# A change to a kernel

A Trainium2 kernel in raw Bass. Each change is traced through the code before it is run; then its result is given, and at the end why.

## The reference

~~~python
import numpy as np
import jax
import jax.numpy as jnp
def _softmax(x, axis=-1):
    return jax.nn.softmax(x, axis=axis)
def _gelu(x):
    return jax.nn.gelu(x, approximate=True)
def _silu(x):
    return jax.nn.silu(x)
def _sigmoid(x):
    return jax.nn.sigmoid(x)
def _layernorm(x, axis=-1, eps=1e-05):
    m = jnp.mean(x, axis=axis, keepdims=True)
    v = jnp.var(x, axis=axis, keepdims=True)
    return (x - m) / jnp.sqrt(v + eps)
def _scatter_add(tgt, idx, src, axis=0):
    return tgt.at[idx].add(src)
def _segment_sum(src, seg, n):
    return jax.ops.segment_sum(src, seg, n)
kernel_name = 'mk_adj_resnorm_d1_adj_r2_d9d0b1'
def setup_inputs(seed: int=0):
    np.random.seed(seed)
    _w = jnp.asarray
    def _rec_inputs():
        import jax
        import jax.numpy as jnp
        _gk = jax.random.key(seed)
        x = -0.0005207 + 1.001 * jax.random.normal(jax.random.fold_in(_gk, 1), (8192, 128), jnp.float32)
        _a = jax.random.bernoulli(jax.random.fold_in(_gk, 2), 0.000488281, (8192, 8192))
        _a = jnp.logical_or(_a, jnp.swapaxes(_a, -1, -2))
        _a = jnp.logical_or(_a, jnp.eye(8192, dtype=bool))
        _af = _a.astype(jnp.float32)
        adj = _af
        return (x, adj)
    x, adj = _rec_inputs()
    def _L0_gnn_setup():
        import jax, jax.numpy as jnp
        import numpy as np
        NEG_INF = -9000000000000000.0
        NEG_SLOPE = 0.2
        key = jax.random.key(seed)
        k1, k2, k3, k4 = jax.random.split(key, 4)
        N, d_in, d_out = (4096, 128, 128)
        x = jax.random.normal(k1, (N, d_in), dtype=jnp.float32)
        adj = jax.random.randint(k2, (N, N), 0, 2).astype(jnp.float32)
        W = jax.random.normal(k3, (d_in, d_out), dtype=jnp.float32) * (1.0 / np.sqrt(d_in))
        a = jax.random.normal(k4, (2 * d_out,), dtype=jnp.float32) * (1.0 / np.sqrt(2 * d_out))
        return {'x': x, 'adj': adj, 'W': W, 'a': a}
    _L0_gnn_all = _L0_gnn_setup()
    _L0_gnn_in = {k: v for k, v in _L0_gnn_all.items() if k in ('W', 'a')}
    del _L0_gnn_all
    return {'x': x, 'adj': adj, 'L0_gnn_W': _L0_gnn_in['W'], 'L0_gnn_a': _L0_gnn_in['a']}
def reference(x, adj, L0_gnn_W, L0_gnn_a):
    import jax
    import jax.numpy as jnp
    def _L0_gnn_ref(x, adj, W, a):
        import jax, jax.numpy as jnp
        import numpy as np
        NEG_INF = -9000000000000000.0
        NEG_SLOPE = 0.2
        d_out = W.shape[1]
        Wh = x @ W
        e_src = Wh @ a[:d_out]
        e_dst = Wh @ a[d_out:]
        e = jax.nn.leaky_relu(e_src[:, None] + e_dst[None, :], NEG_SLOPE)
        N = Wh.shape[0]
        mask = (adj > 0) | jnp.eye(N, dtype=bool)
        e = jnp.where(mask, e, NEG_INF)
        alpha = jax.nn.softmax(e, axis=1)
        h = alpha @ Wh
        return h
    x = _layernorm(x + _L0_gnn_ref(x, adj, L0_gnn_W, L0_gnn_a), axis=-1)
    return x
_drawn_inputs = setup_inputs
def setup_inputs(seed=0):
    import zlib
    import numpy as np
    out = dict(_drawn_inputs(seed))
    spreads = {}
    factors = {}
    for name, (base, spread) in spreads.items():
        noise = np.random.default_rng([zlib.crc32(name.encode()), seed]).standard_normal(out[name].shape)
        drawn = base * np.exp(spread * noise) if base else spread * noise
        out[name] = jnp.asarray(drawn.astype(out[name].dtype))
    for name, factor in factors.items():
        out[name] = (out[name] * factor).astype(out[name].dtype)
    return out
~~~

## The kernel

This version passes the check below. Parts that the changes do not touch are left out, as marked.

~~~python
import concourse.bass as bass
from concourse import mybir
from contextlib import ExitStack
def gat_resnorm_kernel(nc: bass.Bass, x_dram: bass.AP, adj_dram: bass.AP, w_dram: bass.AP, a_dram: bass.AP,
                       out_dram: bass.AP):
    fp32 = mybir.dt.float32
    i32 = mybir.dt.int32
    u32 = mybir.dt.uint32
    u8 = mybir.dt.uint8
    ALU = mybir.AluOpType
    ACT = mybir.ActivationFunctionType
    AX = mybir.AxisListType
    P = 128
    N, D = x_dram.shape
    SLOPE = 0.2
    EPS = 1e-5
    RT = N // P
    Q = 4
    H = 2
    S = P // Q
    K = 4
    TB = H * K
    BR = TB * P
    NB = N // BR
    GR = K * P
    LU = 2
    UNITS = H // LU
    NG = N // GR
    NC = NB
    CQ = BR // Q
    DS = D
    FD = D - 1
    AR = 4
    MB = 3
    MT = 2
    PR = 10
    TR = 2
    XT = 4
    WB = 2
    NX = RT // K
    FIRST = 5
    SPREAD = 2
    MARGIN = 8.0
    HALVES = 4
    LAST = 8
    HALF = GR // 2
    RANGE = 40.0
    TINY = 1e-30
    LOW = -1e30
    MASK_SCALE = 2.0 ** -23
# ... lines 51 to 57 left out
    def quadrant(b):
        return slice(b * S, (b + 1) * S)
    ctx = ExitStack()
    with ctx:
        def sb(name, shape, dt):
            return ctx.enter_context(nc.sbuf_tensor(name, shape, dt))
        def sem(name):
            return ctx.enter_context(nc.semaphore(name))
# ... lines 66 to 68 left out
        rho = sb("rho", [P, 2, GR], fp32)
        whv = sb("whv", [P, RT, DS], fp32)
        pt = sb("pt", [P, PR, GR], fp32)
        x_sb = sb("x_sb", [P, NG, K, D], fp32)
        ht = sb("ht", [P, GR], fp32)
        y = sb("y", [P, K, D], fp32)
        o_sb = sb("o_sb", [P, K, D], fp32)
        eye = sb("eye", [P, K, P], u32)
        ident = sb("ident", [P, P], fp32)
        turn = sb("turn", [P, D + 1], fp32)
        w_sb = sb("w_sb", [P, D], fp32)
        w_ext = sb("w_ext", [P, D + 1], fp32)
        a_row = sb("a_row", [P, 2, D], fp32)
        wa_prod = sb("wa_prod", [P, 2, D], fp32)
        w_mid = sb("w_mid", [P, 1], fp32)
        st = sb("st", [P, 2, RT], fp32)
        q = sb("q", [P, RT], fp32)
        above = sb("above", [P, RT], fp32)
        rho_col = sb("rho_col", [P, P], fp32)
        rho_rows = sb("rho_rows", [RT, P], fp32)
        tmax_p = sb("tmax_p", [P, 1], fp32)
        tmax = sb("tmax", [P, 1], fp32)
        top = sb("top", [P, 1], fp32)
        ends = sb("ends", [P, 2], fp32)
        off = sb("off", [P, 2], fp32)
        off_p = sb("off_p", [P, 1], fp32)
        off_all = sb("off_all", [P, 1], fp32)
        wide = sb("wide", [P, 1], i32)
        shift8 = sb("shift8", [P, 1], fp32)
        shift2 = sb("shift2", [P, 1], fp32)
        den = sb("den", [P, K], fp32)
        rden = sb("rden", [P, K], fp32)
        stats = sb("stats", [P, K, 6], fp32)
        mv = sb("mv", [P, K, 2], fp32)
        eps_sb = sb("eps_sb", [P, 1], fp32)
        std = sb("std", [P, K], fp32)
        rstd = sb("rstd", [P, K], fp32)
        shift = sb("shift", [P, K], fp32)
        diag = sb("diag", [P, RT], fp32)
        t_next = sb("t_next", [P, K], fp32)
# ... lines 109 to 121 left out
        w_std = sb("w_std", [P, 2], fp32)
        xt = [ht[:, :], y.rearrange("p k d -> p (k d)"), o_sb.rearrange("p k d -> p (k d)"), rho[:, 1, :]]
        x_rows_sb = x_sb.rearrange("p (n h) k d -> p n (h k) d", h=H)
        row_slots = N // (K * Q * CQ)
        e_row = adj_sb[:, 0:row_slots, :, :].rearrange("p s m c -> p (s m c)")
# ... lines 127 to 130 left out
        acc = [ctx.enter_context(nc.psum_tensor(f"acc{p}", [P, GR], fp32)) for p in range(2)]
        turned = ctx.enter_context(nc.psum_tensor("turned", [P, 2, GR], fp32))
        proj = ctx.enter_context(nc.psum_tensor("proj", [P, 4, GR], fp32))
        turned_tiles = turned.rearrange("p b (u c) -> p b u c", u=2)
        tr = [proj[:, k, :] for k in range(TR)]
        wh_steps = [t.rearrange("p b (w c) -> p (b w) c", w=WB) for t in (proj[:, 2:4, :], turned[:, :, :])]
        wh_ps = [t.rearrange("p (w c) -> p w c", w=WB)[:, :, 0:D + 1]
                 for t in (proj[:, 2, :], proj[:, 3, :], turned[:, 0, :], turned[:, 1, :])]
        WH = len(wh_ps)
# ... lines 140 to 145 left out
        rho_dram = nc.dram_tensor("rho_dram", (RT, P), fp32, kind="Internal").ap()
        x_in = [sem(f"x_in{t}") for t in range(2)]
        x_pair_in = [sem(f"x_pair_in{u}") for u in range(NX // 2)]
        x_pool_in = [sem(f"x_pool_in{u}") for u in range(NX // 2)]
        w_in = sem("w_in")
        a_in = sem("a_in")
        adj_in = [sem(f"adj_in{k}") for k in range(AR)]
        adj_half_in = [sem(f"adj_half_in{l}") for l in range(LU)]
        zeroed = sem("zeroed")
        ident_ready = sem("ident_ready")
        eye_zeroed = sem("eye_zeroed")
        eye_ready = sem("eye_ready")
        turn_ready = sem("turn_ready")
        consts_ready = sem("consts_ready")
        wmid_step = sem("wmid_step")
        wext_ready = sem("wext_ready")
        xt_psum = sem("xt_psum")
        xt_ready = sem("xt_ready")
        wh_psum = sem("wh_psum")
        wh_taken = sem("wh_taken")
        scores_ready = sem("scores_ready")
        tmaxp_ready = sem("tmaxp_ready")
# ... lines 168 to 187 left out
        mask_half_ready = sem("mask_half_ready")
        mask_ready = sem("mask_ready")
        mask_t_ready = sem("mask_t_ready")
        diag_ready = sem("diag_ready")
        pt_ready = sem("pt_ready")
        pt_used = sem("pt_used")
        half_summed = sem("half_summed")
        ht_ready = sem("ht_ready")
        turned_ready = sem("turned_ready")
        den_ready = sem("den_ready")
        rden_ready = sem("rden_ready")
        y_ready = sem("y_ready")
        stats_ready = sem("stats_ready")
        var_ready = sem("var_ready")
        std_ready = sem("std_ready")
        inv_ready = sem("inv_ready")
        rstd_ready = sem("rstd_ready")
        o_ready = sem("o_ready")
        o_out = sem("o_out")
# ... lines 207 to 228 left out
        SLOTS = NG * NC
        MASKS = SLOTS * UNITS
        TILES = NG * RT
        O_ALL = 16 * Q * (NG - 1)
        O_LAST = 16 * Q * 2
        LOOK = 2
        PARTS = NG + 1
        def tiles_of(p):
            if p < NG - 1:
                return range(K)
            return range((p - NG + 1) * K // 2, (p - NG + 2) * K // 2)
        def span_of(p):
            return slice(tiles_of(p)[0], tiles_of(p)[-1] + 1)
        def group_of(p):
            return min(p, NG - 1)
        def load_x(queue, t, b):
            queue.dma_start(x_sb[quadrant(b), t, :, :].rearrange("p k d -> p (k d)"),
                            x_rows[t // H, t % H, b]).then_inc(x_in[t], 16)
        def load_x_pair(queue, u, b, landed):
            queue.dma_start(x_sb[quadrant(b), 2 * u:2 * u + 2, :, :].rearrange("p h k d -> p h (k d)"),
                            x_pairs[2 * u // H, 2 * u % H // 2, b]).then_inc(landed, 16)
        def wait_x(engine, t):
            if t < 2:
                engine.wait_ge(x_in[t], 16 * Q)
            else:
                engine.wait_ge(x_pair_in[t // 2], 16 * 2)
                engine.wait_ge(x_pool_in[t // 2], 16 * 2)
        def adj_piece(s, b, first, count):
            n, h, c = s // NC // H, s // NC % H, s % NC
            return adj_rows[n, h, :, :, c * BR + b * CQ + first:c * BR + b * CQ + first + count]
        def load_adj(queue, s, b):
            queue.dma_start(adj_sb[quadrant(b), s % AR, :, :], adj_piece(s, b, 0, CQ)).then_inc(adj_in[s % AR], 16)
        def load_adj_half(queue, l, b):
            queue.dma_start(adj_sb[quadrant(b), 0, :, l * P:(l + 1) * P], adj_piece(0, b, l * P, P)
                            ).then_inc(adj_half_in[l], 16)
        def store_last(queue, p, b):
            columns = slice((p - NG + 1) * HALF, (p - NG + 2) * HALF)
            queue.dma_start(out_rows[NB - 1, H - 1, b, :, columns],
                            o_sb[quadrant(b), :, :].rearrange("p k d -> p (k d)")[:, columns]).then_inc(o_last, 16)
# ... lines 268 to 329 left out
        def _(pool):
            nc.gpsimd.memset(ident[:, :], 0.0).then_inc(zeroed, 1)
            pool.wait_ge(zeroed, 1)
            nc.gpsimd.affine_select(out=ident[:, :], in_=ident[:, :], compare_op=ALU.not_equal, fill=1.0, base=0,
# ... lines 334 to 345 left out
            def spread_rho(g):
                if g >= 2:
                    pool.wait_ge(pt_ready, (g - 1) * RT)
                pool.dma_start(rho[:, g % 2, :],
                               rho_dram[g * K:(g + 1) * K, :].rearrange("a i -> (a i)").unsqueeze(0)
                               .broadcast_to([P, GR])).then_inc(rho_in[g % 2], 16)
            def store(g):
                pool.wait_ge(o_ready, g + 1)
                for b in range(Q):
                    pool.dma_start(out_rows[g // H, g % H, b],
                                   o_sb[quadrant(b), :, :].rearrange("p k d -> p (k d)")).then_inc(o_out, 16)
# ... lines 357 to 362 left out
        def _(act):
# ... lines 364 to 368 left out
            def load_next(s, quadrants=range(2, Q)):
                if s < SLOTS:
                    if s >= AR:
                        act.wait_ge(mask_ready, (s - AR + 1) * UNITS)
                    for b in quadrants:
                        load_adj(nc.scalar, s, b)
            def mask(m):
                act.wait_ge(adj_in[m % AR], 16 * Q * (m // AR + (m % AR > 0)))
                if m >= MB:
                    act.wait_ge(mask_t_ready, (m - MB + 1) * LU)
                bits = adj_sb[:, m % AR, :, :].bitcast(i32).rearrange("p m (l w) -> p m l w", l=LU)
                words = mask_sb[:, m % MB, :, :].rearrange("p l (m w) -> p m l w", w=P)
                nc.scalar.activation(words, bits, ACT.Relu, scale=MASK_SCALE).then_inc(mask_ready, 1)
            def mask_half(w):
                m, l = w // LU, w % LU
                if m == 0:
                    act.wait_ge(adj_half_in[l], 16 * Q)
                else:
                    act.wait_ge(adj_in[m % AR], 16 * Q)
                if m >= MB:
                    act.wait_ge(mask_t_ready, (m - MB + 1) * LU)
                bits = adj_sb[:, m % AR, :, l * P:(l + 1) * P].bitcast(i32)
                words = mask_sb[:, m % MB, l, :].rearrange("p (m w) -> p m w", w=P)
                nc.scalar.activation(words, bits, ACT.Relu, scale=MASK_SCALE
                                     ).then_inc(mask_half_ready if l == 0 else mask_ready, 1)
            def copy_x(t):
                act.wait_ge(xt_psum, t + 1)
                if t >= XT:
                    act.wait_ge(wh_psum, t - XT + 1)
                nc.scalar.copy(xt[t % XT], tr[t % TR]).then_inc(xt_ready, 1)
            def scores(t):
                act.wait_ge(scores_ready, t + 1)
                act.wait_ge(shift_ready, 1)
                tiles = slice(t * K, (t + 1) * K)
                nc.scalar.activation(whv[:, tiles, FD], st[:, 0, tiles], ACT.Exp, bias=shift2[:, :],
                                     scale=SLOPE).then_inc(v_ready, 1)
                nc.scalar.activation(q[:, tiles], st[:, 0, tiles], ACT.Exp, bias=shift8[:, :],
                                     scale=1.0 - SLOPE).then_inc(q_ready, 1)
            copy_x(0)
            copy_x(1)
# ... lines 409 to 414 left out
            act.wait_ge(row_ready, 1)
            nc.scalar.activation(rho[:, 0, :], rho[:, 0, :], ACT.Exp, scale=-(1.0 - SLOPE)).then_inc(rho_first, 1)
            mask_half(0)
            scores(1)
# ... lines 419 to 434 left out
            def take_sums(g):
                act.wait_ge(pt_used, (g + 1) * RT)
                if g > 0:
                    act.wait_ge(turned_ready, g)
                nc.scalar.copy(ht[:, :], acc[g % 2][:, :]).then_inc(ht_ready, 1)
            def take_last_sums(half):
                if half == 0:
                    act.wait_ge(turned_ready, NG - 1)
                    act.wait_ge(half_summed, 1)
                else:
                    act.wait_ge(pt_used, TILES)
                columns = slice(half * HALF, (half + 1) * HALF)
                nc.scalar.copy(ht[:, columns], last_ps[half][:, columns]).then_inc(ht_ready, 1)
            def std_of(p):
                act.wait_ge(var_ready, p + 1)
                nc.scalar.activation(std[:, span_of(p)], mv[:, span_of(p), 1], ACT.Sqrt,
                                     bias=eps_sb[:, :]).then_inc(std_ready, 1)
            def normalise(p, tiles):
                act.wait_ge(rstd_ready, min(p + 1, NG))
                if p > 0:
                    act.wait_ge(o_out, 16 * Q * group_of(p))
                for a in tiles:
                    last = nc.scalar.activation(o_sb[:, a, :], y[:, a, :], ACT.Identity, bias=shift[:, a:a + 1],
                                                scale=rstd[:, a:a + 1])
                last.then_inc(o_ready, 1)
            for m in range(HALVES, MASKS):
                mask(m)
                load_next(m + AR - 1)
                g, c = m // NC, m % NC
                if m == HALVES:
                    act.wait_ge(above_ready, 1)
                    act.wait_ge(consts_ready, 1)
                    nc.scalar.activation(rho_col[:, 0:RT], above[:, :], ACT.Exp,
                                         scale=-(1.0 - SLOPE)).then_inc(rhocol_ready, 1)
                elif g > 0 and c == 3:
                    take_sums(g - 1)
                elif g > 0 and c == 4:
                    std_of(g - 1)
                elif g > 0 and c == 6:
                    normalise(g - 1, range(K))
                elif g == LOOK and c == 7:
                    act.wait_ge(wide_ready, 1)
                    is_wide = act.value_load(wide[0:1, 0:1], min_val=0, max_val=1)
            take_last_sums(0)
            std_of(NG - 1)
            take_last_sums(1)
            std_of(NG)
# ... lines 482 to 485 left out
            with act.If(is_wide > 0):
                with act.Fori(0, RT) as r:
                    act.wait_ge(w_scores, r + 1)
                    nc.scalar.activation(e_row, e_row, ACT.Exp, bias=w_max[:, 2:3], accum_out=w_den[:, 0:1])
                    nc.scalar.activation(w_exp[:, :], w_self[:, 1:2], ACT.Exp, bias=w_max[:, 2:3]).then_inc(w_nums, 1)
                    for k in range(RT):
                        act.wait_ge(w_tr, r * RT + (k + 1))
# ... lines 493 to 497 left out
                    act.wait_ge(w_var_ready, r + 1)
                    nc.scalar.activation(w_std[:, 0:1], w_var[:, :], ACT.Sqrt, scale=1.0 / D,
                                         bias=eps_sb[:, :]).then_inc(w_std_ready, 1)
        @block.vector
        def _(dve):
            nc.vector.memset(rho_col[:, RT:P], 0.0)
            nc.vector.memset(eps_sb[:, :], EPS).then_inc(consts_ready, 1)
            dve.wait_ge(w_in, 16)
            nc.vector.reduce_sum(w_mid[:, :], w_sb[:, :], AX.X).then_inc(wmid_step, 1)
            dve.wait_ge(wmid_step, 1)
            nc.vector.tensor_scalar(w_mid[:, :], w_mid[:, :], 1.0 / D, None, ALU.mult).then_inc(wmid_step, 1)
            dve.wait_ge(wmid_step, 2)
            nc.vector.tensor_scalar(w_ext[:, 0:FD], w_sb[:, 0:FD], w_mid[:, :], None,
                                    ALU.subtract).then_inc(wext_ready, 1)
            dve.wait_ge(a_in, 16)
            for k in range(2):
                nc.vector.tensor_tensor_reduce(out=wa_prod[:, k, :], in0=w_sb[:, :], in1=a_row[:, 1 - k, :], scale=1.0,
                                               scalar=0.0, op0=ALU.mult, op1=ALU.add,
                                               accum_out=w_ext[:, FD + k:FD + k + 1]).then_inc(wext_ready, 1)
            dve.wait_ge(eye_zeroed, 1)
            dve.wait_ge(ident_ready, 1)
            for k in range(K):
                last = nc.vector.tensor_copy(eye_bytes[:, k, :, k], ident[:, :])
            last.then_inc(eye_ready, 1)
            nc.vector.tensor_copy(turn[:, 0:FD], ident[:, 0:FD])
            nc.vector.tensor_scalar(turn[:, FD:D], ident[:, FD:D], 1.0, None, ALU.subtract)
            nc.vector.tensor_copy(turn[:, D:D + 1], ident[:, FD:D]).then_inc(turn_ready, 1)
            def keep_scores(t):
                dve.wait_ge(wh_psum, t + 1)
                nc.vector.tensor_copy(st[:, :, t * K:(t + 1) * K].rearrange("p c k -> p k c"),
                                      wh_steps[t % 2][:, :, FD:FD + 2]).then_inc(scores_ready, 1)
            def take_projection(t):
                tiles = slice(t * K, (t + 1) * K)
                dve.wait_ge(v_ready, t + 1)
                nc.vector.tensor_tensor(whv[:, tiles, 0:FD], wh_steps[t % 2][:, :, 0:FD],
                                        whv[:, tiles, FD:D].broadcast_to([P, K, FD]), ALU.mult).then_inc(wh_taken, 1)
            keep_scores(0)
            dve.wait_ge(scores_ready, 1)
# ... lines 536 to 538 left out
            dve.wait_ge(tmax_ready, 1)
            nc.vector.tensor_scalar(shift2[:, :], tmax[:, :], MARGIN, -SLOPE, ALU.add, ALU.mult)
            nc.vector.tensor_scalar(shift8[:, :], tmax[:, :], MARGIN, -(1.0 - SLOPE), ALU.add, ALU.mult)
            nc.vector.tensor_scalar(top[:, :], tmax[:, :], MARGIN, None, ALU.add).then_inc(shift_ready, 1)
            take_projection(0)
            dve.wait_ge(shift_ready, 1)
            dve.wait_ge(s_psum, 1)
            nc.vector.tensor_scalar(rho[:, 0, :], s_ps, top[:, :], 0.0, ALU.add, ALU.max).then_inc(row_ready, 1)
            keep_scores(1)
            take_projection(1)
            keep_scores(2)
            def scores_of_rows():
                dve.wait_ge(scores_ready, NX)
                nc.vector.tensor_scalar(above[:, :], st[:, 1, :], top[:, :], 0.0,
                                        ALU.add, ALU.max).then_inc(above_ready, 1)
            def span_of_t():
                nc.vector.reduce_max(ends[:, 0:1], st[:, 0, :], AX.X)
                nc.vector.tensor_reduce(ends[:, 1:2], st[:, 0, :], AX.X, ALU.min).then_inc(ends_ready, 1)
                dve.wait_ge(ends_ready, 1)
                nc.vector.tensor_scalar(off[:, 0:1], ends[:, 0:1], top[:, :], RANGE, ALU.subtract, ALU.add)
                nc.vector.tensor_scalar(off[:, 1:2], ends[:, 1:2], top[:, :], -1.0, ALU.subtract, ALU.mult
                                        ).then_inc(off_step, 1)
                dve.wait_ge(off_step, 1)
                nc.vector.reduce_max(off_p[:, :], off[:, :], AX.X).then_inc(offp_ready, 1)
            def transpose_mask(w):
                g, c, h = w // (NC * H), w // H % NC, w % H
                m, l = w // LU, w % LU
                if m < HALVES and l == 0:
                    dve.wait_ge(mask_half_ready, m + 1)
                else:
                    dve.wait_ge(mask_ready, m + 1)
                if w >= MT:
                    dve.wait_ge(pt_ready, (w - MT + 1) * K)
                nc.vector.transpose(mask_t[:, w % MT, :], mask_sb[:, m % MB, l, :].bitcast(u32)
                                    ).then_inc(mask_t_ready, 1)
                if g == c * H + h:
                    dve.wait_ge(mask_t_ready, w + 1)
                    if g == 0:
                        dve.wait_ge(eye_ready, 1)
                    nc.vector.tensor_tensor(mask_t[:, w % MT, :], mask_t[:, w % MT, :],
                                            eye.rearrange("p k i -> p (k i)"), ALU.bitwise_or).then_inc(diag_ready, 1)
            def numerators(n):
                g, t, w, k = n // RT, n % RT, n // K, n % K
                if k == 0:
                    dve.wait_ge(mask_t_ready, w + 1)
                    if g == w // H % NC * H + w % H:
                        dve.wait_ge(diag_ready, g + 1)
                if t == 0:
                    if g == 0:
                        dve.wait_ge(rho_first, 1)
                    else:
                        dve.wait_ge(rho_in[g % 2], 16 * ((g + 1) // 2 if g % 2 else g // 2))
                if g == 0 and k == 0:
                    dve.wait_ge(q_ready, t // K + 1)
                if n >= PR:
                    dve.wait_ge(pt_used, n - PR + 1)
                nc.vector.scalar_tensor_tensor(out=pt[:, n % PR, :], in0=rho[:, g % 2, :], scalar=q[:, t:t + 1],
                                               in1=mask_bytes[w % MT][:, :, k], op0=ALU.max, op1=ALU.min
                                               ).then_inc(pt_ready, 1)
            def clear_denominators(p):
                tiles = tiles_of(p)
                dve.wait_ge(turned_ready, p + 1)
                nc.vector.tensor_scalar(den[:, span_of(p)].rearrange("p (b u) -> p b u", u=2),
                                        turned_tiles[:, tiles[0] // 2:(tiles[-1] + 1) // 2, :, D], TINY, None,
                                        ALU.max).then_inc(den_ready, 1)
            def invert_denominators(p):
                dve.wait_ge(den_ready, p + 1)
                nc.vector.reciprocal(rden[:, span_of(p)], den[:, span_of(p)]).then_inc(rden_ready, 1)
            def add_residual(p):
                g = group_of(p)
                dve.wait_ge(rden_ready, p + 1)
                if p > 0:
                    dve.wait_ge(o_ready, g)
                for a in tiles_of(p):
                    last = nc.vector.scalar_tensor_tensor(out=y[:, a, :], in0=turned_tiles[:, a // 2, a % 2, 0:D],
                                                          scalar=rden[:, a:a + 1], in1=x_sb[:, g, a, :],
                                                          op0=ALU.mult, op1=ALU.add)
                last.then_inc(y_ready, 1)
            def row_stats(p):
                dve.wait_ge(y_ready, p + 1)
                for a in tiles_of(p):
                    last = nc.vector.bn_stats(stats[:, a, :], y[:, a, :])
                last.then_inc(stats_ready, 1)
            def row_variances(p):
                dve.wait_ge(stats_ready, p + 1)
                for a in tiles_of(p):
                    last = nc.vector.bn_aggr(mv[:, a, :], stats[:, a, :])
                last.then_inc(var_ready, 1)
            def invert_std(p):
                dve.wait_ge(std_ready, p + 1)
                nc.vector.reciprocal(rstd[:, span_of(p)], std[:, span_of(p)]).then_inc(inv_ready, 1)
            def shifts(p):
                dve.wait_ge(inv_ready, p + 1)
                dve.wait_ge(var_ready, p + 1)
                nc.vector.scalar_tensor_tensor(out=shift[:, span_of(p)], in0=mv[:, span_of(p), 0], scalar=-1.0,
                                               in1=rstd[:, span_of(p)], op0=ALU.mult, op1=ALU.mult
                                               ).then_inc(rstd_ready, 1)
            transpose_mask(0)
            for n in range(TILES):
                numerators(n)
                if n % K == (0 if n >= RT else 2) and n // K + 1 < SLOTS * H:
                    transpose_mask(n // K + 1)
                g, t = n // RT, n % RT
                if g == 0 and t == 0:
                    take_projection(2)
                    keep_scores(3)
                elif g == 0 and t == 1:
                    take_projection(3)
                    keep_scores(4)
                elif g == 0 and t == 2:
                    take_projection(4)
                    keep_scores(FIRST)
                elif g == 0 and t % SPREAD == 1 and FIRST + (t - 3) // SPREAD < NX:
                    take_projection(FIRST + (t - 3) // SPREAD)
                elif g == 0 and t % SPREAD == 0 and FIRST + (t - 2) // SPREAD < NX:
                    keep_scores(FIRST + (t - 2) // SPREAD)
                elif g == 0 and t == 28:
                    scores_of_rows()
                elif g == 0 and t == 30:
                    span_of_t()
                elif g == 0 and t == 44:
                    dve.wait_ge(rho_t_psum, 1)
                    nc.vector.tensor_copy(rho_rows[:, :], rho_t_ps[0:RT, 0:P]).then_inc(rho_rows_ready, 1)
                elif g == 0 and t == 45:
                    dve.wait_ge(off_spread, 1)
                    nc.vector.reduce_max(off_all[:, :], off_ps, AX.X).then_inc(off_ready, 1)
                elif g == 1 and t == 2:
                    dve.wait_ge(off_ready, 1)
                    nc.vector.tensor_scalar(wide[:, :], off_all[:, :], RANGE, None, ALU.is_ge).then_inc(wide_ready, 1)
                elif g > 0 and t == 20:
                    clear_denominators(g - 1)
                elif g > 0 and t == 21:
                    invert_denominators(g - 1)
                elif g > 0 and t == 22:
                    add_residual(g - 1)
                elif g > 0 and t == 23:
                    row_stats(g - 1)
                elif g > 0 and t == 24:
                    row_variances(g - 1)
                elif g > 0 and t == 34:
                    invert_std(g - 1)
                elif g > 0 and t == 35:
                    shifts(g - 1)
                elif g == LOOK and t == 40:
                    dve.wait_ge(wide_ready, 1)
                    is_wide = dve.value_load(wide[0:1, 0:1], min_val=0, max_val=1)
            for p in range(NG - 1, PARTS):
                clear_denominators(p)
                invert_denominators(p)
                add_residual(p)
                row_stats(p)
                row_variances(p)
                invert_std(p)
                if p < NG:
                    dve.wait_ge(inv_ready, p + 1)
                    dve.wait_ge(o_out, 16 * Q * (NG - 1))
                    for a in tiles_of(p):
                        last = nc.vector.tensor_scalar(o_sb[:, a, :], y[:, a, :], mv[:, a, 0:1], rstd[:, a:a + 1],
                                                       ALU.subtract, ALU.mult)
                    last.then_inc(o_ready, 1)
                else:
                    shifts(p)
            dve.wait_ge(rstd_ready, NG)
            for a in tiles_of(NG)[1:]:
                nc.vector.tensor_scalar(o_sb[:, a, :], y[:, a, :], rstd[:, a:a + 1], shift[:, a:a + 1],
                                        ALU.mult, ALU.add).then_inc(o_ready, 1)
            def wide_tile(n, a):
                own = [0]
                def tied(instruction, least):
                    own[0] += 1
                    instruction.then_inc(w_own, 1)
                    dve.wait_ge(w_own, least + own[0])
# ... lines 711 to 714 left out
                dve.wait_ge(w_in_adj, r * (16 * Q) + 16 * Q)
                tied(nc.vector.tensor_scalar(e_row, e_row, 0.0, LOW, ALU.is_le, ALU.mult), base)
                tied(nc.vector.tensor_tensor(e_row, e_row, t_row, ALU.add), base)
                tied(nc.vector.reduce_max(w_t[:, 0:1], e_row, AX.X), base)
                tied(nc.vector.tensor_tensor(w_t[:, 1:2], w_t[:, 0:1], t_i, ALU.max), base)
                tied(nc.vector.tensor_tensor(w_max[:, 0:1], w_t[:, 1:2], s_i, ALU.add), base)
                tied(nc.vector.scalar_tensor_tensor(out=w_max[:, 1:2], in0=w_max[:, 0:1], scalar=SLOPE,
                                                    in1=w_max[:, 0:1], op0=ALU.mult, op1=ALU.max), base)
                tied(nc.vector.tensor_scalar(w_max[:, 2:3], w_max[:, 1:2], -1.0, None, ALU.mult), base)
                tied(nc.vector.tensor_tensor(w_self[:, 0:1], s_i, t_i, ALU.add), base)
                tied(nc.vector.scalar_tensor_tensor(out=w_self[:, 1:2], in0=w_self[:, 0:1], scalar=SLOPE,
                                                    in1=w_self[:, 0:1], op0=ALU.mult, op1=ALU.max), base)
                tied(nc.vector.tensor_scalar(e_row, e_row, s_i, None, ALU.add), base)
                nc.vector.scalar_tensor_tensor(out=e_row, in0=e_row, scalar=SLOPE, in1=e_row,
                                               op0=ALU.mult, op1=ALU.max).then_inc(w_scores, 1)
                dve.wait_ge(w_nums, r + 1)
                tied(nc.vector.scalar_tensor_tensor(out=w_add[:, :], in0=adj_ii, scalar=0.0, in1=w_exp[:, :],
# ... lines 732 to 735 left out
                nc.vector.scalar_tensor_tensor(out=w_px[:, :], in0=x_i, scalar=w_add[:, :], in1=acc[0][:, 0:D],
                                               op0=ALU.mult, op1=ALU.add).then_inc(w_px_ready, 1)
                dve.wait_ge(w_h, r + 1)
                tied(nc.vector.scalar_tensor_tensor(out=w_y[:, :], in0=acc[1][:, 0:D], scalar=w_den[:, 2:3],
# ... lines 740 to 746 left out
                tied(nc.vector.reciprocal(w_std[:, 1:2], w_std[:, 0:1]), base)
                nc.vector.tensor_scalar(w_o[:, :], w_y[:, :], w_std[:, 1:2], None, ALU.mult).then_inc(w_o_ready, 1)
                dve.wait_ge(w_out, r * (16 * Q) + 16 * Q)
                dve.sem_inc(w_free, 1)
                return own[0]
            W_OWN = 19
# ... lines 753 to 771 left out
        def _(pe):
            def idle_turns(count):
                for _ in range(count):
                    nc.tensor.transpose(wh_ps[WH - 1][:, 0, 0:P], ident[:, :], ident[:, :])
            def transpose_x(t):
                wait_x(pe, t)
                if t >= TR:
                    pe.wait_ge(xt_ready, t - TR + 1)
                for k in range(K):
                    last = nc.tensor.transpose(tr[t % TR][:, k * P:(k + 1) * P], x_sb[:, t, k, :], ident[:, :])
                last.then_inc(xt_psum, 1)
            def project_x(t):
                pe.wait_ge(xt_ready, t + 1)
                if t >= 2:
                    pe.wait_ge(wh_taken, t - 1)
                for k in range(K):
                    last = nc.tensor.matmul(wh_steps[t % 2][:, k, 0:D + 1], xt[t % XT][:, k * P:(k + 1) * P],
                                            w_ext[:, :], start=True, stop=True)
                last.then_inc(wh_psum, 1)
            pe.wait_ge(ident_ready, 1)
            idle_turns(10)
# ... lines 793 to 797 left out
            pe.wait_ge(tmaxp_ready, 1)
            nc.tensor.transpose(tmax_ps, tmax_p[:, :].broadcast_to([P, P]), ident[:, :]).then_inc(tmax_spread, 1)
            nc.tensor.matmul(s_ps, w_ext[:, D:D + 1].broadcast_to([P, P]), xt[0],
                             start=True, stop=True).then_inc(s_psum, 1)
            project_x(1)
            for t in range(2, FIRST):
                transpose_x(t + 1)
                project_x(t)
            def aggregate(n):
# ... lines 807 to 809 left out
                if t == 0 and g == 0:
                    pe.wait_ge(tmax_ready, 1)
                elif t == 0 and g == 1:
                    pe.wait_ge(row_ready, 1)
                elif t == 0:
                    pe.wait_ge(ht_ready, g - 1)
                pe.wait_ge(pt_ready, n + 1)
                nc.tensor.matmul(acc[g % 2][:, :], whv[:, t, 0:D], pt[:, n % PR, :],
                                 start=t == 0, stop=t == RT - 1).then_inc(pt_used, 1)
            def aggregate_half(n, half):
                g, t = n // RT, n % RT
                columns = slice(half * HALF, (half + 1) * HALF)
                if t == 0:
                    pe.wait_ge(ht_ready, g - 1)
                pe.wait_ge(pt_ready, n + 1)
                last = nc.tensor.matmul(last_ps[half][:, columns], whv[:, t, 0:D], pt[:, n % PR, columns],
                                        start=t == 0, stop=t == RT - 1)
                if half == 1:
                    last.then_inc(pt_used, 1)
                elif t == RT - 1:
                    last.then_inc(half_summed, 1)
            def turn_sums(p):
                g = group_of(p)
                if g > 0:
                    pe.wait_ge(y_ready, g)
                else:
                    pe.wait_ge(turn_ready, 1)
                    pe.wait_ge(wh_taken, NX)
                pe.wait_ge(ht_ready, p + 1)
                for a in tiles_of(p):
                    last = nc.tensor.matmul(turned_tiles[:, a // 2, a % 2, 0:D + 1], ht[:, a * P:(a + 1) * P],
                                            turn[:, :], start=True, stop=True)
                last.then_inc(turned_ready, 1)
            for n in range(TILES - LAST):
                if n < TILES - RT:
                    aggregate(n)
                else:
                    aggregate_half(n, 0)
                    aggregate_half(n, 1)
                if n % SPREAD == 1 and FIRST + n // SPREAD < NX:
                    if FIRST + n // SPREAD + 1 < NX:
                        transpose_x(FIRST + n // SPREAD + 1)
                    project_x(FIRST + n // SPREAD)
                elif n == 38:
                    pe.wait_ge(rhocol_ready, 1)
                    nc.tensor.transpose(rho_t_ps[:, 0:P], rho_col[:, :], ident[:, :]).then_inc(rho_t_psum, 1)
                    pe.wait_ge(offp_ready, 1)
                    nc.tensor.transpose(off_ps, off_p[:, :].broadcast_to([P, P]), ident[:, :]
                                        ).then_inc(off_spread, 1)
                elif n // RT > 0 and n % RT == 8:
                    turn_sums(n // RT - 1)
                elif n == LOOK * RT:
                    pe.wait_ge(wide_ready, 1)
                    is_wide = pe.value_load(wide[0:1, 0:1], min_val=0, max_val=1)
# ... lines 864 to 870 left out
            with pe.If(is_wide > 0):
                with pe.Fori(0, NB * H) as c:
                    pe.wait_ge(w_tnext_ready, c + 1)
                    for k in range(K):
                        last = nc.tensor.transpose(wide_ps[:, k * P:(k + 1) * P],
                                                   t_next[:, k:k + 1].broadcast_to([P, P]), ident[:, :])
                    last.then_inc(w_spread, 1)
                pe.wait_ge(w_x_in, 16)
                with pe.Fori(0, RT) as r:
                    pe.wait_ge(w_nums, r + 1)
                    for k in range(RT + 1):
                        if k < RT:
                            if k >= TR:
                                pe.wait_ge(w_copied, r * RT + (k - TR + 1))
                            nc.tensor.transpose(tr[k % TR][:, 0:P], e_row[:, k * P:(k + 1) * P],
                                                ident[:, :]).then_inc(w_tr, 1)
                        if k > 0:
                            pe.wait_ge(w_copied, r * RT + k)
# ... lines 889 to 891 left out
                    pe.wait_ge(w_px_ready, r + 1)
                    nc.tensor.transpose(tr[0][:, 0:P], w_px[:, :], ident[:, :]).then_inc(w_pxt_psum, 1)
                    pe.wait_ge(w_pxt_ready, r + 1)
                    nc.tensor.matmul(acc[1][:, 0:D], w_pxt[:, :], w_sb[:, :],
                                     start=True, stop=True).then_inc(w_h, 1)
_INS = ["x", "adj", "L0_gnn_W", "L0_gnn_a"]
_OUTS = [((8192, 128), "float32")]
def kernel(**inputs):
# ... lines 900 to 905 left out
    for name in _INS:
        a = _np.ascontiguousarray(inputs[name])
        arrays[f"in_{name}_dram"] = a
        args.append(nc.dram_tensor(f"in_{name}_dram", a.shape, _mybir.dt.from_np(a.dtype), kind="ExternalInput").ap())
    for i, (shape, dtype) in enumerate(_OUTS):
        dt = _mybir.dt.from_np(_np.dtype(dtype))
        args.append(nc.dram_tensor(f"out_{i}_dram", shape, dt, kind="ExternalOutput").ap())
# ... lines 913 to 916 left out
~~~

## The check

Each version is built for the chip and then run in the instruction-level simulator with its race detector on. The run must end, and the outputs must be finite and agree with the reference within bounds. A version can fail by a data race, a semaphore race, a deadlock, NaN or inf, wrong values, a read of memory that it has not written, or a refusal by the build. The simulator fills memory that was never written with NaN and refuses most reads of bytes that still belong to an earlier tile. The race detector takes semaphore waits and drains, with what follows from them, as order. Queue order serves between TensorE's matmuls and transposes, except in the row-tile case below; on another engine it does not order a compute instruction's write after an earlier compute instruction's read, whatever the distance. It also counts as data races, when nothing orders them, two engines on one PSUM bank and 32-partition quadrant, reads included; two matmuls from different row tiles of one tiling mode into one bank and quadrant; and two Pool instructions in which different Q7 cores both read or both write the same 16 partitions, the cores being counted from each operand's start partition. A wait on an engine's compute instruction covers its earlier compute instructions. Most reads of SBUF or PSUM bytes last written under another tensor's name are refused, padding included.

## Change 1, to the kernel above

~~~diff
--- before.py
+++ after.py
@@ -75,7 +75,10 @@
         o_sb = sb("o_sb", [P, K, D], fp32)
         eye = sb("eye", [P, K, P], u32)
         ident = sb("ident", [P, P], fp32)
-        turn = sb("turn", [P, D + 1], fp32)
+        x_neg = sb("x_neg", [P, NG, K], fp32)
+        square = sb("square", [P, K, D], fp32)
+        var = sb("var", [P, K], fp32)
+        y_sum = sb("y_sum", [P, K], fp32)
         w_sb = sb("w_sb", [P, D], fp32)
         w_ext = sb("w_ext", [P, D + 1], fp32)
         a_row = sb("a_row", [P, 2, D], fp32)
@@ -96,7 +99,6 @@
         wide = sb("wide", [P, 1], i32)
         shift8 = sb("shift8", [P, 1], fp32)
         shift2 = sb("shift2", [P, 1], fp32)
-        den = sb("den", [P, K], fp32)
         rden = sb("rden", [P, K], fp32)
         stats = sb("stats", [P, K, 6], fp32)
         mv = sb("mv", [P, K, 2], fp32)
@@ -155,7 +157,8 @@
         ident_ready = sem("ident_ready")
         eye_zeroed = sem("eye_zeroed")
         eye_ready = sem("eye_ready")
-        turn_ready = sem("turn_ready")
+        x_neg_ready = sem("x_neg_ready")
+        y_most_ready = sem("y_most_ready")
         consts_ready = sem("consts_ready")
         wmid_step = sem("wmid_step")
         wext_ready = sem("wext_ready")
@@ -194,7 +197,6 @@
         half_summed = sem("half_summed")
         ht_ready = sem("ht_ready")
         turned_ready = sem("turned_ready")
-        den_ready = sem("den_ready")
         rden_ready = sem("rden_ready")
         y_ready = sem("y_ready")
         stats_ready = sem("stats_ready")
@@ -445,10 +447,28 @@
                     act.wait_ge(pt_used, TILES)
                 columns = slice(half * HALF, (half + 1) * HALF)
                 nc.scalar.copy(ht[:, columns], last_ps[half][:, columns]).then_inc(ht_ready, 1)
+            def mean_x(g):
+                if g > 0:
+                    act.wait_ge(x_neg_ready, g)
+                for a in range(K):
+                    last = nc.scalar.activation(square[:, a, :], x_sb[:, g, a, :], ACT.Copy, scale=-1.0 / D,
+                                                accum_out=x_neg[:, g, a:a + 1])
+                last.then_inc(x_neg_ready, 1)
+            def variances(g):
+                act.wait_ge(y_ready, g + 1)
+                act.wait_ge(x_neg_ready, g + 1)
+                for a in range(K):
+                    last = nc.scalar.activation(square[:, a, :], y[:, a, :], ACT.Square, bias=x_neg[:, g, a:a + 1],
+                                                accum_out=var[:, a:a + 1])
+                last.then_inc(var_ready, 1)
             def std_of(p):
                 act.wait_ge(var_ready, p + 1)
-                nc.scalar.activation(std[:, span_of(p)], mv[:, span_of(p), 1], ACT.Sqrt,
-                                     bias=eps_sb[:, :]).then_inc(std_ready, 1)
+                if p < NG - 1:
+                    nc.scalar.activation(std[:, :], var[:, :], ACT.Sqrt, scale=1.0 / D,
+                                         bias=eps_sb[:, :]).then_inc(std_ready, 1)
+                else:
+                    nc.scalar.activation(std[:, span_of(p)], mv[:, span_of(p), 1], ACT.Sqrt,
+                                         bias=eps_sb[:, :]).then_inc(std_ready, 1)
             def normalise(p, tiles):
                 act.wait_ge(rstd_ready, min(p + 1, NG))
                 if p > 0:
@@ -468,7 +488,10 @@
                                          scale=-(1.0 - SLOPE)).then_inc(rhocol_ready, 1)
                 elif g > 0 and c == 3:
                     take_sums(g - 1)
+                elif c == 2:
+                    mean_x(g)
                 elif g > 0 and c == 4:
+                    variances(g - 1)
                     std_of(g - 1)
                 elif g > 0 and c == 6:
                     normalise(g - 1, range(K))
@@ -519,9 +542,6 @@
             for k in range(K):
                 last = nc.vector.tensor_copy(eye_bytes[:, k, :, k], ident[:, :])
             last.then_inc(eye_ready, 1)
-            nc.vector.tensor_copy(turn[:, 0:FD], ident[:, 0:FD])
-            nc.vector.tensor_scalar(turn[:, FD:D], ident[:, FD:D], 1.0, None, ALU.subtract)
-            nc.vector.tensor_copy(turn[:, D:D + 1], ident[:, FD:D]).then_inc(turn_ready, 1)
             def keep_scores(t):
                 dve.wait_ge(wh_psum, t + 1)
                 nc.vector.tensor_copy(st[:, :, t * K:(t + 1) * K].rearrange("p c k -> p k c"),
@@ -595,32 +615,35 @@
                 nc.vector.scalar_tensor_tensor(out=pt[:, n % PR, :], in0=rho[:, g % 2, :], scalar=q[:, t:t + 1],
                                                in1=mask_bytes[w % MT][:, :, k], op0=ALU.max, op1=ALU.min
                                                ).then_inc(pt_ready, 1)
-            def clear_denominators(p):
+            def invert_denominators(p):
                 tiles = tiles_of(p)
                 dve.wait_ge(turned_ready, p + 1)
-                nc.vector.tensor_scalar(den[:, span_of(p)].rearrange("p (b u) -> p b u", u=2),
-                                        turned_tiles[:, tiles[0] // 2:(tiles[-1] + 1) // 2, :, D], TINY, None,
-                                        ALU.max).then_inc(den_ready, 1)
-            def invert_denominators(p):
-                dve.wait_ge(den_ready, p + 1)
-                nc.vector.reciprocal(rden[:, span_of(p)], den[:, span_of(p)]).then_inc(rden_ready, 1)
+                nc.vector.reciprocal(rden[:, span_of(p)].rearrange("p (b u) -> p b u", u=2),
+                                     turned_tiles[:, tiles[0] // 2:(tiles[-1] + 1) // 2, :, FD]).then_inc(rden_ready, 1)
             def add_residual(p):
                 g = group_of(p)
                 dve.wait_ge(rden_ready, p + 1)
                 if p > 0:
                     dve.wait_ge(o_ready, g)
                 for a in tiles_of(p):
-                    last = nc.vector.scalar_tensor_tensor(out=y[:, a, :], in0=turned_tiles[:, a // 2, a % 2, 0:D],
-                                                          scalar=rden[:, a:a + 1], in1=x_sb[:, g, a, :],
-                                                          op0=ALU.mult, op1=ALU.add)
-                last.then_inc(y_ready, 1)
+                    last = nc.vector.scalar_tensor_tensor(out=y[:, a, 0:FD], in0=turned_tiles[:, a // 2, a % 2, 0:FD],
+                                                          scalar=rden[:, a:a + 1], in1=x_sb[:, g, a, 0:FD],
+                                                          op0=ALU.mult, op1=ALU.add, accum_out=y_sum[:, a:a + 1])
+                last.then_inc(y_most_ready, 1)
+            def last_feature(p):
+                g = group_of(p)
+                dve.wait_ge(x_neg_ready, g + 1)
+                dve.wait_ge(y_most_ready, p + 1)
+                nc.vector.scalar_tensor_tensor(out=y[:, span_of(p), FD], in0=x_neg[:, g, span_of(p)], scalar=-float(D),
+                                               in1=y_sum[:, span_of(p)], op0=ALU.mult, op1=ALU.subtract
+                                               ).then_inc(y_ready, 1)
             def row_stats(p):
                 dve.wait_ge(y_ready, p + 1)
                 for a in tiles_of(p):
                     last = nc.vector.bn_stats(stats[:, a, :], y[:, a, :])
                 last.then_inc(stats_ready, 1)
             def row_variances(p):
-                dve.wait_ge(stats_ready, p + 1)
+                dve.wait_ge(stats_ready, p - NG + 2)
                 for a in tiles_of(p):
                     last = nc.vector.bn_aggr(mv[:, a, :], stats[:, a, :])
                 last.then_inc(var_ready, 1)
@@ -629,10 +652,8 @@
                 nc.vector.reciprocal(rstd[:, span_of(p)], std[:, span_of(p)]).then_inc(inv_ready, 1)
             def shifts(p):
                 dve.wait_ge(inv_ready, p + 1)
-                dve.wait_ge(var_ready, p + 1)
-                nc.vector.scalar_tensor_tensor(out=shift[:, span_of(p)], in0=mv[:, span_of(p), 0], scalar=-1.0,
-                                               in1=rstd[:, span_of(p)], op0=ALU.mult, op1=ALU.mult
-                                               ).then_inc(rstd_ready, 1)
+                nc.vector.tensor_tensor(shift[:, span_of(p)], x_neg[:, group_of(p), span_of(p)], rstd[:, span_of(p)],
+                                        ALU.mult).then_inc(rstd_ready, 1)
             transpose_mask(0)
             for n in range(TILES):
                 numerators(n)
@@ -666,26 +687,22 @@
                     dve.wait_ge(off_ready, 1)
                     nc.vector.tensor_scalar(wide[:, :], off_all[:, :], RANGE, None, ALU.is_ge).then_inc(wide_ready, 1)
                 elif g > 0 and t == 20:
-                    clear_denominators(g - 1)
+                    invert_denominators(g - 1)
                 elif g > 0 and t == 21:
-                    invert_denominators(g - 1)
+                    add_residual(g - 1)
                 elif g > 0 and t == 22:
-                    add_residual(g - 1)
-                elif g > 0 and t == 23:
-                    row_stats(g - 1)
-                elif g > 0 and t == 24:
-                    row_variances(g - 1)
-                elif g > 0 and t == 34:
+                    last_feature(g - 1)
+                elif g > 0 and t == 40:
                     invert_std(g - 1)
-                elif g > 0 and t == 35:
+                elif g > 0 and t == 41:
                     shifts(g - 1)
-                elif g == LOOK and t == 40:
+                elif g == LOOK and t == 48:
                     dve.wait_ge(wide_ready, 1)
                     is_wide = dve.value_load(wide[0:1, 0:1], min_val=0, max_val=1)
             for p in range(NG - 1, PARTS):
-                clear_denominators(p)
                 invert_denominators(p)
                 add_residual(p)
+                last_feature(p)
                 row_stats(p)
                 row_variances(p)
                 invert_std(p)
@@ -833,12 +850,10 @@
                 if g > 0:
                     pe.wait_ge(y_ready, g)
                 else:
-                    pe.wait_ge(turn_ready, 1)
                     pe.wait_ge(wh_taken, NX)
                 pe.wait_ge(ht_ready, p + 1)
                 for a in tiles_of(p):
-                    last = nc.tensor.matmul(turned_tiles[:, a // 2, a % 2, 0:D + 1], ht[:, a * P:(a + 1) * P],
-                                            turn[:, :], start=True, stop=True)
+                    last = nc.tensor.transpose(turned_tiles[:, a // 2, a % 2, 0:P], ht[:, a * P:(a + 1) * P], ident[:, :])
                 last.then_inc(turned_ready, 1)
             for n in range(TILES - LAST):
                 if n < TILES - RT:
~~~

### Trace

1. Hunks in order.
- Buffers: `turn` goes; `x_neg` [128,16,4], `square` [128,4,128], `var` and `y_sum` [128,4] come. `den` goes.
- Semaphores: `turn_ready` and `den_ready` go; `x_neg_ready` and `y_most_ready` come.
- ACT: new `mean_x` and `variances`; `std_of` reads `var` for p < NG-1.
- ACT loop: `elif c == 2: mean_x(g)`; `variances(g - 1)` before `std_of` at c == 4.
- DVE setup: the three writes of `turn` are removed.
- DVE: `clear_denominators` is removed; `invert_denominators` reads column FD of `turned`; `add_residual` writes 0:FD and accumulates `y_sum`; `last_feature` is new; `row_variances` waits with `p - NG + 2`; `shifts` uses `x_neg`.
- DVE schedule: slots move to t = 20, 21, 22, 40, 41, 48; the tail gains `last_feature`.
- PE: `turn_sums` uses a transpose with `ident`, and its wait on `turn_ready` is gone.

2. Constants. N = 8192, D = 128, GR = 512, so NG = 16. BR = 8 * 128 = 1024, so NB = NC = 8. UNITS = 2 // 2 = 1, SLOTS = 128, MASKS = 128. RT = 64, PARTS = 17, HALVES = 4.

3. Space. Removed: 516 + 16 bytes per partition. Added: 256 + 2048 + 16 + 16 = 2336. Growth is 1804 bytes; some buffers are in left-out lines, so no total is formed. The semaphore count is unchanged: two out, two in.

4. Is the algebra kept? The old `turn` had identity columns 0..126, a column 127 of minus one in rows 0..126 and zero in row 127, and column 128 selecting row 127, the denominator. A plain transpose leaves the denominator in column FD = 127, which `turned_tiles[..., FD]` reads. The last feature must be x[127] minus the sum of the first 127 centred values. `y_sum` is the sum of y[0:127], and `x_neg * -128` is the sum of all x. Their difference is x[127] minus the sum of centred h. The row mean is then mean(x), so `bias=x_neg` centres the squares, `scale=1.0 / D` in `Sqrt` gives the variance, and `shift = x_neg * rstd` is right. The values agree.

5. New operands. `nc.tensor.transpose` writes fp32 128 columns at 256-column offsets within two banks, each inside one bank. `reciprocal` reads PSUM in fp32 on VectorE, one tensor input. `add_residual` has one PSUM tensor and one SBUF tensor. `last_feature` has two SBUF inputs, both starting at partition 0. ACT writes `square` in SBUF. Each fits the engine's access.

6. Who increments `x_neg_ready`? The only increment is `last.then_inc(x_neg_ready, 1)` in `mean_x`. Its waiters are `mean_x(g)` for g > 0 with value g, `variances(g)` with g + 1, and `last_feature(p)` with g + 1. The first call therefore has to be `mean_x(0)`.

7. Run the ACT loop by hand. It is `for m in range(HALVES, MASKS)`, so m starts at 4.
- m = 4: g = 0, c = 4; the branch `m == HALVES` is taken.
- m = 5, 6, 7: g = 0, c = 5, 6, 7; no branch applies.
- m = 8, 9: g = 1, c = 0, 1; no branch.
- m = 10: g = 1, c = 2; `mean_x(1)` is called.
The trip with g = 0 and c = 2 would be m = 2, which this loop does not contain. Masks 0 to 3 are handled before it by `mask_half`.

8. Could another place call `mean_x(0)`? `mean_x` is introduced by this change, and the diff adds just one call, inside the loop. The left-out ACT lines before the definition and after the loop are not altered by any hunk: the line offset entering the ACT hunk is +3 -1 +1 -1 = +2, matching 445 to 447. Nothing in unchanged text can use a name that did not exist. No call with g = 0 exists.

9. Consequence at m = 10. `mean_x(1)` executes `act.wait_ge(x_neg_ready, g)` with g = 1. The semaphore is 0, and the only instruction that raises it stands after this wait on the same queue. ACT stops for ever.

10. How far do the others go? ACT has issued `mask(10)` before the branch. `take_sums(0)` is at m = 11 and is not reached, so `ht_ready` stays 0. PE reaches n = 72, where `turn_sums(0)` waits for `ht_ready >= 1`, and stops. DVE runs on until its waits on later masks, `pt_used` or, at g = 1, t = 20, `turned_ready >= 1` hold it. No path returns an increment of `x_neg_ready`.

11. Anything failing before that point? Up to m = 10 the changed execution consists only of the missing writes of `turn`. Its removed signal had one printed waiter, `turn_sums(0)`, and `ident` is covered there by PE's earlier `pe.wait_ge(ident_ready, 1)`. `eye_ready` still follows the last eye copy. `square`, `x_neg`, `var` and `y_sum` have not yet been touched, so no unwritten read or new race arises early.

12. Remaining counts, had the run continued. `stats_ready` is raised only for p = 15 and 16, and `p - NG + 2` gives 1 and 2. `var_ready` would get 15 from ACT and then 16 and 17 from DVE, matching `std_of`. `rden_ready`, `y_most_ready` and `y_ready` rise once per p, and the waits of p + 1 match. `shifts` drops its `var_ready` wait, but `inv_ready` follows `std_ready`, which follows ACT's variances and their `x_neg_ready` wait for p < 15; for p = 16, `last_feature` supplies the latter. These do not alter the finding.

13. Weighing. The left-out parts of `aggregate`, `kernel` and `wide_tile` do not bear on this cycle. The stall at m = 10 happens on every schedule, because the first call is `mean_x(1)` and it waits for a count only `mean_x(0)` could supply. The arithmetic looks sound but would not be reached. The forecast is a hang.

Verdict before the run: it deadlocks (chance of passing: 2 in 100).

### Result

The version deadlocked.

~~~text
DeadlockException: Deadlock detected!
simulate(): machine quiescent with 49 timeline(s) still parked — deadlock:
  core 0 I-118: parked on SemWait { wait: SyncWait { sync_type: semaphore, id: 163, ant_name: Some("mask_ready"), wait_mode: sem_ge_imm, wait_value: Some(12), wait_reg: None }, receive_overhead_ns: 0 }
  core 0 I-1208: parked on SemWait { wait: SyncWait { sync_type: semaphore, id: 130, ant_name: Some("x_neg_ready"), wait_mode: sem_ge_imm, wait_value: Some(1), wait_reg: None }, receive_overhead_ns: 8 }
  core 0 I-2960: parked on SemWait { wait: SyncWait { sync_type: semaphore, id: 167, ant_name: Some("pt_used"), wait_mode: sem_ge_imm, wait_value: Some(74), wait_reg: None }, receive_overhead_ns: 7 }
  core 0 I-7466: parked on SemWait { wait: SyncWait { sync_type: semaphore, id: 169, ant_name: Some("ht_ready"), wait_mode: sem_ge_imm, wait_value: Some(1), wait_reg: None }, receive_overhead_ns: 29 }
[cut]
~~~

## Trying a fix

Steps 7 to 9 found it: ACT's `x_neg_ready` at 0 against 1 is `mean_x(1)` at m = 10. PE's `ht_ready` 1 and the numerators' `pt_used` 74 (n = 83) follow. A repair must call `mean_x(0)` earlier on ACT; m = 5 is a free trip.

~~~diff
--- before.py
+++ after.py
@@ -489,4 +489,6 @@
                 elif g > 0 and c == 3:
                     take_sums(g - 1)
+                elif m == HALVES + 1:
+                    mean_x(0)
                 elif c == 2:
                     mean_x(g)
~~~

`mean_x(0)` waits for nothing and raises `x_neg_ready` to 1 before m = 10; the trips at c = 2 bring it to 16, which `last_feature(15)` and `last_feature(16)` need. Its read of `x_sb` is ordered by ACT's earlier `copy_x(0)`, which waits on PE's transposes; later groups likely have the same cover in left-out lines. No space is added. The hidden risk is the untested `accum_out` path or a race on `square`, but `ht_ready` to `y_ready` orders its rewrites. Chance of passing: 85 in 100.

The patched version passed the check.

The run confirms that one earlier call frees the chain and that nothing hidden behind it fails the check; the patched version was not run on a chip. The patch cures the fault: `mean_x(0)` adds the missing first increment. It keeps the whole change. A call just before the loop, after `copy_x(0)`, would also do. For later groups' loads the forecast guessed at left-out lines; no run tested them alone. The forecast's `ht_ready` to `y_ready` orders only the writes of `square` by `variances(g - 1)` after those of `mean_x(g)`; the later rewrite by `mean_x(g + 1)` is ordered after `variances(g - 1)` by the wait on `rstd_ready` in `normalise(g - 1)`.

## Why change 1 failed

The rule comes from the code: a wait cannot precede its only producer on one queue. Before the change ACT already waited on a semaphore of its own, in `load_next` on `mask_ready`, but for a count that earlier masks raise; and no printed branch with `g > 0` needed a trip of the same branch with g = 0. A chip would hang too (not run); the Trainium skill's page on debugging hangs names unsatisfiable semaphore waits as a cause.

The trace in hindsight. The forecast was right and for the real cause. Steps 6 to 9 decided it. Step 10 is loose where it lets DVE stop on "at g = 1, t = 20, `turned_ready >= 1`": `pt_used` is 73, so DVE stops at n = 83, which is t = 19, and never gets to t = 20. The other counts recompute correctly, 1804 bytes and the offset of +2 included. Step 8 rules out a call in left-out lines by the hunk offsets, a sound argument that the message bears out. The patched version settles the doubts over the algebra, the new operands and the later counts of steps 4, 5 and 12 for the check alone.

To carry over. When a change adds a self-chained step, one that waits on its own semaphore for every index but the first, to a branch of a loop that starts above zero, work out whether the first index's branch condition is ever met inside the loop's real range and, if it is not, whether another call makes the first count before the second index waits for it.
